# A change to a kernel

A Trainium2 kernel in raw Bass. Each change is traced through the code before it is run; then its result is given, and at the end why.

## The inputs

From the reference program:

~~~python
kernel_name = 'mk_flamingo_gated_d2_seqx_r4_1c288c'
~~~

The reference program's inputs, by name, type and shape:

~~~text
x: float32 [2, 512, 256]
ctx_768: float32 [2, 1024, 192]
mask_BxS2_bk0: bool [2, 1024]
g_xattn: float32 [2]
g_ffn: float32 [2]
L0_xattn_ln_x_g: float32 [192]
L0_xattn_ln_x_b: float32 [192]
L0_xattn_ln_l_g: float32 [256]
L0_xattn_ln_l_b: float32 [256]
L0_xattn_qn_g: float32 [64]
L0_xattn_kn_g: float32 [64]
L0_xattn_Wq: float32 [256, 256]
L0_xattn_Wkv: float32 [512, 192]
L0_xattn_Wlkv: float32 [512, 256]
L0_xattn_Wo: float32 [256, 256]
L0_xattn_bo: float32 [256]
L0_ffn_k0: bool [512, 1024]
L0_ffn_k1: bool [1024, 1024]
L0_ffn_k2: bool [1024, 256]
L0_ffn_s0: float32 []
L0_ffn_s1: float32 []
L0_ffn_s2: float32 []
L1_xattn_Wq: float32 [256, 1024]
L1_xattn_Wk: float32 [192, 1024]
L1_xattn_Wv: float32 [192, 1024]
L1_xattn_Wo: float32 [1024, 256]
L1_xattn_bo: float32 [256]
L1_ffn_gate_w: float32 [16, 256]
L1_ffn_gate_bias: float32 [16]
L1_ffn_w1: float32 [16, 192, 256]
L1_ffn_w2: float32 [16, 256, 192]
L1_ffn_w3: float32 [16, 192, 256]
L1_ffn_ws1: float32 [192, 256]
L1_ffn_ws2: float32 [256, 192]
L1_ffn_ws3: float32 [192, 256]
~~~

## The kernel

This version passes the check below. Parts that the changes do not touch are left out, as marked.

~~~python
from contextlib import ExitStack
import concourse.bass as bass
from concourse import mybir
from concourse.alu_op_type import AluOpType as ALU
F32 = mybir.dt.float32
F32R = mybir.dt.float32r
U8 = mybir.dt.uint8
U32 = mybir.dt.uint32
ACT = mybir.ActivationFunctionType
AX = mybir.AxisListType
P = 128
NB, S, D = 2, 512, 256
KT = D // P
TT = S // P
NCTX, DC = 1024, 192
DC1 = DC - P
CT = NCTX // P
DH = 64
# ... lines 19 to 22 left out
UNITS = 16
BLOCKS = UNITS // 2
# ... lines 25 to 28 left out
LN_EPS = 1e-5
SCALE = DH ** -0.5
BIG = 3.0e38
PROJ_BANKS = [0, 1, 3, 4, 0, 1, 3, 4, 2, 5, 3, 4, 2, 5]
# ... lines 33 to 38 stand in the diff
W1 = {"q": 0, "k": 512, "v": 1024, "wo": 1536}
W1_COLS = 2048
WE_COLS = 768
CHUNK = 1024
R_LN, R_W, R_XC = 0, 4096, 10240
R_AT = 2048
# ... lines 45 to 47 left out
CONST = ["ln_x_g0", "ln_x_g1", "ln_x_b0", "ln_x_b1", "ln_l_g0", "ln_l_g1", "ln_l_b0", "ln_l_b1",
# ... lines 49 to 55 left out
def program(nc, stack, x_d, ctx_d, ctxT_d, mask_d, cst_d, bo_d, gbias_d, w0_d, k0_d, k1_d, k2_d, w1_d,
            gw_d, we_d, eye_d, ones_d, iota_d, out_d, comb_d):
    def sb(name, shape, dt=F32):
        return stack.enter_context(nc.sbuf_tensor(name, shape, dt))
# ... lines 60 to 66 stand in the diff
    half_ones = sb("half_ones", [P, 2])
    tg = sb("tg", [P, 8])
    bo = sb("bo", [P, D])
    st6 = sb("st6", [P, 8, 6])
    mv = sb("mv", [P, 8, 2])
    rstd = sb("rstd", [P, 16])
    nmax = sb("nmax", [P, 8])
    sums = sb("sums", [P, 32])
    rr = sb("rr", [P, 128])
# ... lines 76 to 90 stand in the diff
            self.layer = layer
            nk = NK0 if layer == 0 else NK1
            self.nk, self.kt, self.ng, self.nb = nk, nk // P, nk // 512, nk // 512
            at = R_ATT0 if layer == 0 else R_ATT1
            def take(cols):
                nonlocal at
                at += cols
# ... lines 98 to 111 stand in the diff
            self.score = [PS[:, 3 * r:3 * r + self.nb, :].rearrange("p b n -> p (b n)") for r in range(2)]
        def turn(self, u, g_):
            if g_ == 0:
# ... lines 115 to 122 stand in the diff
    h1 = [R[:, 18432 + 8192 * j:18432 + 8192 * (j + 1)].rearrange("p (k n) -> p k n", k=MT) for j in range(2)]
    fw0 = R[:, 34816:36864].rearrange("p (k n) -> p k n", k=KT)
# ... lines 125 to 128 left out
    k0b = FA[:, 2560:3584].bitcast(U8).rearrange("p (k n) -> p k n", k=4)
# ... lines 130 to 138 left out
    gst = wst[:, 1536:1568]
    names = (
# ... lines 141 to 147 stand in the diff
        "gw_split gate_done gate_sig rt_comb rt_turned rt_copied e_split_in e_split_out g_done u_done e_comb e_silu e_full e_hi e_lo e_y "
        "out_ready dve_step act_step pool_step pool_free").split()
    s = {n: sem(n) for n in names}
    def first(eng, name, value):
        if not isinstance(value, int) or value > 0:
            eng.wait_ge(s[name], value)
    class Steps:
        def __init__(self, eng, name):
            self.eng, self.sem, self.base, self.n = eng, s[name], 0, 0
# ... lines 157 to 159 left out
        def wait(self):
            self.eng.wait_ge(self.sem, self.base + self.n)
    mm = nc.tensor.matmul
    eye_ap = eye[:, :]
# ... lines 164 to 175 left out
    def wpair(layer, name, kt, width, a, b, rows=P):
        lo, hi = wcol(layer, name, kt, width, a, b)
        return WH[0:rows, lo:hi], WL[0:rows, lo:hi]
    def context_passes(layer, name, width, a, b, xc, c, z, weights_first):
        w0, w1 = wpair(layer, name, 0, width, a, b), wpair(layer, name, 1, width, a, b)
        x0 = tuple(xc[j][:, 0, c:z] for j in range(2))
# ... lines 182 to 188 stand in the diff
        sp.sem_inc(s["f3_done"], AHEAD_F3)
        sp.sem_inc(s["e_y"], AHEAD_Y)
        sp.sem_inc(s["g_done"], AHEAD_G)
        sp.dma_start(x[:, 0:TT, :], x_d[0].rearrange("(t p) n -> p t n", p=P)).then_inc(s["x_in0"], 16)
        sp.dma_start(cst[:, 0:NC_], cst_d).then_inc(s["cst_in"], 16)
        sp.dma_start(eye[:, :], eye_d).then_inc(s["cst_in"], 16)
# ... lines 195 to 202 stand in the diff
        sp.dma_start(x[:, TT:2 * TT, :], x_d[1].rearrange("(t p) n -> p t n", p=P)).then_inc(s["x_in1"], 16)
# ... lines 204 to 221 stand in the diff
            kt, h = c // 2, c % 2
            for to in ((0,) if kt == 0 else (0, DC1)):
# ... lines 224 to 226 left out
        def ffn_load(m):
            sp.dma_start(k12b[:, m % 2, 0:FF], k1_d[m]).then_inc(s[f"k1_in{m % 2}"], 16)
            sp.dma_start(k12b[:, m % 2, FF:FF + D], k2_d[m]).then_inc(s[f"k1_in{m % 2}"], 16)
# ... lines 230 to 272 left out
    def _(pool):
        step = Steps(pool, "pool_step")
# ... lines 275 to 281 left out
        def copy_queries(L, C, count):
            name = "qk0_hi" if L.layer == 0 else "pj_hi"
            pool.wait_ge(s[name], count)
            for slot in range(HG):
                rows, other = halves[slot % 2]
                pool.sem_inc(s["pool_free"], 1)
                g.tensor_scalar(L.q[other, slot, :], L.q[rows, slot, :].bitcast(F32), 1.0, 0.0, ALU.mult,
# ... lines 289 to 295 stand in the diff
            last = split(WH[:, c * CHUNK:(c + 1) * CHUNK], WL[:, c * CHUNK:(c + 1) * CHUNK], src)
            if c == W0["kv"] // CHUNK + 1:
                step(last)
                step.wait()
                last = stack_low(W0["kv"] + 512, 512)
            last.then_inc(s["w0_split"], 1)
            if c == W0["kv"] // CHUNK + 1:
                pool.wait_ge(s["w0_split"], c + 1)
        for b in range(NB):
            pool.wait_ge(s["ln_xn"], 2 * b + 1)
            pool.wait_ge(s["bo_gated"], 1)
# ... lines 307 to 309 left out
            pool.wait_ge(s["cx_hi"], 4 * b + 4)
            pool.wait_ge(s["bo_added"], b + 1)
            g.tensor_scalar(XC0[0][DC1:P, 1, :], XC0[0][0:DC1, 1, :].bitcast(F32), 1.0, 0.0, ALU.mult,
# ... lines 313 to 320 stand in the diff
                pool.wait_ge(s["f3_done"], AHEAD_F3 + 2 * m - 2)
            step(g.tensor_scalar(fw1[:, m % 2].rearrange("p k n -> p (k n)"), k12b[:, m % 2, 0:FF], 2.0, -1.0, ALU.mult, ALU.add))
            step.wait()
            g.tensor_scalar(fw2[:, m % 2], k12b[:, m % 2, FF:FF + D], 2.0, -1.0, ALU.mult, ALU.add).then_inc(s["fw1_ready"], 1)
            if m == 1:
                for c in range(4):
                    kt, h = c // 2, c % 2
                    pool.wait_ge(s[f"ctxT_in{h}"], 16 if kt == 0 else 48)
                    cols = slice(1024 * h, 1024 * h + 1024)
                    split(XC1[0][:, kt, cols], XC1[1][:, kt, cols], FB[:, cols]).then_inc(s["xc_lo"], 1)
# ... lines 331 to 374 left out
        with pool.Fori(0, ET // 2) as i:
            for r in range(2):
# ... lines 377 to 379 left out
                g.tensor_scalar(ew[r][0][:, 0:512], est[:, r, 0:512], 1.0, 0.0, ALU.mult, ALU.add).then_inc(s["pool_step"], 1)
                pool.wait_ge(s["pool_step"], base + 4 * i + 2 * r + 1)
                g.tensor_tensor(ew[r][1][:, 0:512], est[:, r, 0:512], ew[r][0][:, 0:512].bitcast(F32),
                                ALU.subtract).then_inc(s["e_split_in"], 1)
                pool.wait_ge(s["e_y"], AHEAD_Y + 4 * i + 2 * r - 2)
                pool.sem_inc(s["pool_free"], 1)
                g.tensor_scalar(ew[r][0][:, 512:768], est[:, r, 512:768], 1.0, 0.0, ALU.mult, ALU.add).then_inc(s["pool_step"], 1)
                pool.wait_ge(s["pool_step"], base + 4 * i + 2 * r + 2)
                g.tensor_tensor(ew[r][1][:, 512:768], est[:, r, 512:768], ew[r][0][:, 512:768].bitcast(F32),
# ... lines 389 to 399 stand in the diff
            G0 = L.ng * UNITS * C if L.layer == 0 else 32 * C + 32
# ... lines 401 to 404 left out
            elif L.layer == 0 and u >= 2:
                pe.wait_ge(s["p_lo"], G0 + L.ng * (u - 2) + n + 1)
# ... lines 407 to 412 left out
        def attention(L, b, C, filler=None):
# ... lines 414 to 461 left out
        def out_rows(C):
            pe.wait_ge(s["rspread"], 2 * C + 2)
            for p in range(2):
                for qt in range(TT):
# ... lines 466 to 493 stand in the diff
            pe.wait_ge(s["w0_split"], 3)
            def square_sums(i):
                pe.wait_ge(s["qk0_sq"], 8 * b + i + 1)
# ... lines 497 to 500 left out
                last.then_inc(s["qk0_ss"], 1)
            lat = [(LNH0[:, kt, :], LNL0[:, kt, :]) for kt in range(KT)]
            for i in range(8):
                if i >= 4:
                    pe.wait_ge(s["qk0_sq"], 8 * b + i - 3)
                if i < 2:
                    passes = three([(wpair(0, "q", kt, 256, i * P, i * P + P), lat[kt]) for kt in range(KT)])
                else:
# ... lines 509 to 511 left out
                    else:
                        passes = three([(wpair(0, "lkv", kt, 512, p * P, p * P + P), lat[kt]) for kt in range(KT)])
                group(PS[:, i % 4, :], passes).then_inc(s["qk0_done"], 1)
# ... lines 515 to 521 stand in the diff
                    passes = context_passes(0, "kv", 512, 256, 512, XC0, t * P, t * P + P, False)
                else:
                    c = (t - CT) * P
# ... lines 525 to 530 stand in the diff
                pe.wait_ge(s["qk0_spread"], 8 * b + i + 1)
                for tt in range(TT):
# ... lines 533 to 549 stand in the diff
                pe.wait_ge(s["f_act"], j - 3)
            passes = [(fw0[:, kt, m * P:m * P + P], X[:, kt, h * 512:h * 512 + 512])
                      for kt in range(KT) for X in (LNH, LNL)]
# ... lines 553 to 559 stand in the diff
                pe.wait_ge(s["fw1_ready"], m + 1)
# ... lines 561 to 598 left out
        def heads(g_, more):
            for b in range(NB):
# ... lines 601 to 603 left out
                def next_projections(u):
# ... lines 605 to 608 left out
                    pe.wait_ge(s["expd"], UNITS * C + u)
# ... lines 610 to 614 left out
                if nxt:
                    project(1 - b, J1, range(6, 8))
                    first_scores(C + 1, J1, 0)
                    pe.wait_ge(s["at_norm"], 2 * C + 2)
# ... lines 619 to 625 stand in the diff
            if u == 0:
# ... lines 627 to 647 left out
        pe.wait_ge(s["x_att"], 4 + 4 * NG1)
        for b in range(NB):
            ln_turn(4 * NB + b + 1, LN_BANKS[b])
            pe.wait_ge(s["ln_lo"], 6 * NB + 2 * (b + 1))
        pe.wait_ge(s["gw_split"], 1)
        for t in range(NB * TT):
            c = t * P
            passes = three([((LNH[:, kt, c:c + P], LNL[:, kt, c:c + P]), (gw[0][:, kt, :], gw[1][:, kt, :]))
                            for kt in range(KT)])
# ... lines 657 to 663 stand in the diff
                                       eye_ap)
        last.then_inc(s["rt_turned"], 1)
        pe.wait_ge(s["rt_copied"], 2)
        def gate_up(j, tile, r, h):
# ... lines 668 to 670 left out
            for part in (1, 0):
                c = part * 256
                pairs = [((ew[r][0][:, c + kt * P:c + kt * P + P], ew[r][1][:, c + kt * P:c + kt * P + P]),
# ... lines 674 to 699 left out
    def _(act):
        a_ = nc.scalar.activation
        col = {n: cst[:, i:i + 1] for i, n in enumerate(CONST)}
        def ln_root(n, cols=TT):
            act.wait_ge(s["ln_var"], n)
            a_(rstd[:, 8:8 + cols], rstd[:, 0:cols], ACT.Sqrt).then_inc(s["ln_std"], 1)
        def ln_split(n, b, dst):
            act.wait_ge(s["ln_turned"], n)
            for kt in range(KT):
                a_(dst[:, kt, b * S:b * S + S], PS[:, LN_BANKS[b][kt], :], ACT.Copy).then_inc(s["ln_hi"], 1)
# ... lines 710 to 719 left out
        def attention(L, b, C, filler=None):
# ... lines 721 to 729 left out
            for u in range(UNITS + 3):
                if u >= 4 and u % 2 == 0:
                    out_copy(u // 2 - 2)
                if u < UNITS:
                    for g_ in range(L.ng):
                        G = G0 + L.ng * u + g_
                        act.wait_ge(s["turned"], G + 1)
                        if g_ == 0:
                            first(act, "pv_done", K0 + u // 2 - 1)
                        a_(L.pt[0][:, (u // 2) % 2, 4 * g_:4 * g_ + 4, (u % 2) * P:(u % 2) * P + P],
                           L.turn(u, g_).rearrange("p (t n) -> p t n", t=4), ACT.Copy).then_inc(s["p_hi"], 1)
                if u + 1 < UNITS:
# ... lines 742 to 798 stand in the diff
            a_(hf[:, j % 2, :], PS[:, j % 4, :], ACT.Relu, scale=tg[:, 4:5]).then_inc(s["f_act"], 1)
        with act.Fori(0, MT // 2) as i:
            for c in range(4):
                act.wait_ge(s["f2_done"], 4 * i + c + 1)
                act.wait_ge(s["f_lo"], 2 * MT + 4 * i + c - 1)
                a_(hf[:, c % 2, :], PS[:, c, :], ACT.Relu, scale=tg[:, 5:6]).then_inc(s["f_act"], 1)
        def project_hi(J0, jobs, order=range(14), banks=PROJ_BANKS):
            for n in jobs:
                j = order[n]
                act.wait_ge(s["pj_done"], J0 + n + 1)
                src = PS[:, banks[n], :]
# ... lines 810 to 819 left out
        def heads(g_, more):
            for b in range(NB):
# ... lines 822 to 824 left out
                def next_projections(u):
                    project_hi(J1, {UNITS: range(2), UNITS + 1: range(2, 4)}.get(u, ()))
                attention(L1, b, C, next_projections if nxt else None)
# ... lines 828 to 834 stand in the diff
        ln_root(3 * NB + 1)
# ... lines 836 to 849 left out
        with act.Fori(0, ET // 2) as i:
            for c in range(4):
                act.wait_ge(s["g_done"], AHEAD_G + 4 * i + c + 1)
                a_(silu[:, c % 2, :], PS[:, 2 * (c % 2), :], ACT.Silu).then_inc(s["e_silu"], 1)
                act.wait_ge(s["e_full"], 4 * i + c + 1)
                act.wait_ge(s["e_y"], AHEAD_Y + 4 * i + c - 1)
                a_(eh[:, c % 2, 0, :], hful[:, c % 2, :], ACT.Copy).then_inc(s["e_hi"], 1)
    @block.vector
    def _(dve):
        step = Steps(dve, "dve_step")
# ... lines 860 to 881 stand in the diff
            for kt in range(KT):
                dve.wait_ge(s["ln_hi"], 2 * (n - 1) + kt + 1)
                cols = slice(b * S, b * S + S)
                inc(v.tensor_tensor(LNL[:, kt, cols], PS[:, LN_BANKS[b][kt], :], LNH[:, kt, cols].bitcast(F32), ALU.subtract), "ln_lo")
# ... lines 886 to 897 left out
        def attention(L, b, C, filler=None):
            U0, K0 = UNITS * C, BLOCKS * C
            G0 = L.ng * UNITS * C if L.layer == 0 else 32 * C + 32
            def split(u):
                for g_ in range(L.ng):
                    dve.wait_ge(s["p_hi"], G0 + L.ng * u + g_ + 1)
                    hi, lo = (L.pt[j][:, (u // 2) % 2, 4 * g_:4 * g_ + 4, (u % 2) * P:(u % 2) * P + P] for j in range(2))
                    turned = L.turn(u, g_).rearrange("p (t n) -> p t n", t=4)
                    inc(v.tensor_tensor(lo, turned, hi.bitcast(F32), ALU.subtract), "p_lo")
# ... lines 907 to 914 left out
            def spread_sums():
# ... lines 916 to 919 left out
                for p in range(2):
                    for qh in range(2):
                        src = rr[:, 8 * p + 4 * qh:8 * p + 4 * qh + 4].rearrange("p (h q) -> p q h", h=2)
                        dst = FA[:, 512 * p + 256 * qh:512 * p + 256 * qh + 256].rearrange("p (q h c) -> p q h c", q=2, h=2)
# ... lines 924 to 938 left out
        def out_norm(L, C):
            dve.wait_ge(s["o_sum"], BLOCKS * C + BLOCKS)
# ... lines 941 to 950 stand in the diff
                dve.wait_ge(s["wo_done"], 2 * C + w + 1)
                xt = x[:, b * TT + 2 * w:b * TT + 2 * w + 2, :].rearrange("p t n -> p (t n)")
                inc(v.scalar_tensor_tensor(xt, PS[:, 6 + w, :], tg[:, L.layer:L.layer + 1], xt, ALU.mult, ALU.add), "x_att")
# ... lines 954 to 957 left out
        step(v.tensor_scalar(tg[:, 5:6], cst[:, s0 + 1:s0 + 2], 2.0, None, ALU.mult))
# ... lines 959 to 1016 stand in the diff
                c = 1792 + 512 * (i % 2)
# ... lines 1018 to 1023 stand in the diff
                if i < 8:
                    dve.wait_ge(s["qk0_rb"], 8 * b + i + 1)
                    gain = tg[:, 7:8] if i < 2 else cst[:, q_ + 1:q_ + 2]
                    raw = FA[:, 512 * i:512 * i + 512]
# ... lines 1028 to 1052 stand in the diff
            dve.wait_ge(s["f_hi"], j + 1)
# ... lines 1054 to 1059 stand in the diff
                dve.wait_ge(s["f3_done"], AHEAD_F3 + 4 * i + c - 1)
                ffn_split(2 * MT + 4 * i + c, c % 2, fh2[:, c % 2, 0, :], fh2[:, c % 2, 1, :])
        def x_update(gate, name, banks=range(4)):
# ... lines 1063 to 1068 left out
        def project_lo(J0, jobs, order=range(14), banks=PROJ_BANKS):
            for n in jobs:
                j = order[n]
                dve.wait_ge(s["pj_hi"], J0 + n + 1)
                src = PS[:, banks[n], :]
                if j < 6:
                    for h, (rows, other) in enumerate(halves):
# ... lines 1076 to 1078 left out
                        else:
                            p, cols = (j - 2) // 2, slice((j - 2) % 2 * 512, (j - 2) % 2 * 512 + 512)
# ... lines 1081 to 1086 left out
        def heads(g_, more):
            for b in range(NB):
# ... lines 1089 to 1096 left out
                out_norm(L1, C)
                if nxt:
# ... lines 1099 to 1105 stand in the diff
        dve.wait_ge(s["bo_in"], 32)
        inc(v.tensor_scalar(bo[:, :], bo[:, :], tg[:, 1:2], None, ALU.mult), "bo_gated")
# ... lines 1108 to 1112 left out
        dve.wait_ge(s["ln_turned"], 2 * NB)
# ... lines 1114 to 1271 left out
~~~

## The check

Each version is built for the chip and then run in the instruction-level simulator with its race detector on. The run must end, and the outputs must be finite and agree with the reference within bounds. A version can fail by a data race, a semaphore race, a deadlock, NaN or inf, wrong values, a read of memory that it has not written, or a refusal by the build. The simulator fills memory that was never written with NaN and refuses most reads of bytes that still belong to an earlier tile.

## Change 1, to the kernel above

~~~diff
--- before.py
+++ after.py
@@ -33,6 +33,7 @@
 AHEAD_F3, AHEAD_Y, AHEAD_G = 2, 4, 4
 FIRST_ORDER = [2, 3, 4, 5, 6, 7, 8, 9, 10, 11, 12, 13, 0, 1]
 FIRST_BANKS = [0, 1, 2, 3, 0, 1, 2, 3, 0, 1, 2, 3, 2, 3]
+CTX_BANKS = [3, 4, 2, 5]
 LN_BANKS = [(0, 1), (6, 7)]
 W0 = {"q": 0, "lkv": 512, "kv": 1536, "wo": 2560}
 W0_COLS = 3072
@@ -60,7 +61,6 @@
     def sem(name):
         return stack.enter_context(nc.semaphore(name))
     R = sb("R", [P, R_COLS], F32R)
-    zero = sb("zero", [P, P], F32R)
     x = sb("x", [P, NB * TT, D])
     eye = sb("eye", [P, P])
     cst = sb("cst", [P, 52])
@@ -76,15 +76,22 @@
     FA = sb("FA", [P, 4096])
     FB = sb("FB", [P, 2816])
     wst = sb("wst", [P, 2048])
+    xs = sb("xs", [P, 512])
+    mvc = sb("mvc", [P, 8, 2])
     LNH0 = R[:, R_LN:R_LN + 1024].rearrange("p (k n) -> p k n", k=KT)
     LNL0 = R[:, R_LN + 1024:R_LN + 2048].rearrange("p (k n) -> p k n", k=KT)
     LNH = R[:, R_LN:R_LN + 2048].rearrange("p (k n) -> p k n", k=KT)
     LNL = R[:, R_LN + 2048:R_LN + 4096].rearrange("p (k n) -> p k n", k=KT)
     XC0 = [R[:, R_XC + 2048 * j:R_XC + 2048 * (j + 1)].rearrange("p (k n) -> p k n", k=2) for j in range(2)]
     XC1 = [R[:, R_XC + 4096 * j:R_XC + 4096 * (j + 1)].rearrange("p (k n) -> p k n", k=2) for j in range(2)]
+    zero = R[:, 9728:9728 + P]
     WH = R[:, R_W:R_W + W0_COLS]
     WL = R[:, R_W + W0_COLS:R_W + 2 * W0_COLS]
-    xn = FA[:, 1536:2560].rearrange("p (t n) -> p t n", t=TT)
+    xn = [FA[:, 1536 + D * t:1536 + D * (t + 1)] for t in range(TT)]
+    early = [wst[:, 1536:1792], wst[:, 1792:2048], xs[:, 0:256], xs[:, 256:512]]
+    ctx_v = [buf[:, 0:CT * DC].rearrange("p (t n) -> p t n", t=CT) for buf in (FA, wst)]
+    ctx_aff = [[FB[:, 1792 + 512 * kt:2304 + 512 * kt] for kt in range(2)],
+               [FA[:, 1024 + 512 * kt:1536 + 512 * kt] for kt in range(2)]]
     PS = stack.enter_context(nc.psum_tensor("PS", [P, 8, 512], F32))
     class Attention:
         def __init__(self, layer):
@@ -98,14 +105,14 @@
                 return R[:, at - cols:at]
             self.q = take(HG * 512).rearrange("p (j n) -> p j n", j=HG)
             self.k = take(HG * nk).rearrange("p (j n) -> p j n", j=HG)
-            self.q_lo = (take(1024) if layer == 1 else R[:, R_LN:R_LN + 1024]).rearrange("p (j n) -> p j n", j=2)
+            self.q_lo = (take(1024) if layer == 1 else R[:, R_AT:R_AT + 1024]).rearrange("p (j n) -> p j n", j=2)
             self.v = take(self.kt * 512).rearrange("p (t h c) -> p t h c", h=HG, c=P)
             self.pt = [take(2 * self.kt * 256).rearrange("p (r t n) -> p r t n", r=2, t=self.kt) for _ in range(2)]
             if layer == 1:
-                self.at = [take(1024).rearrange("p (j n) -> p j n", j=2) for _ in range(2)]
+                self.at = [[take(1024).rearrange("p (j n) -> p j n", j=2) for _ in range(2)]] * NB
             else:
-                self.at = [R[:, R_AT + 1024 * j:R_AT + 1024 * (j + 1)].rearrange("p (j n) -> p j n", j=2)
-                           for j in range(2)]
+                self.at = [[R[:, at_b + 1024 * j:at_b + 1024 * (j + 1)].rearrange("p (j n) -> p j n", j=2)
+                            for j in range(2)] for at_b in (R_AT, R_XC)]
             self.probs = FA[:, 0:2 * nk].rearrange("p (r n) -> p r n", r=2)
             self.tmp = FA[:, 3072:3584].rearrange("p (r n) -> p r n", r=2)
             self.wo = (W0 if layer == 0 else W1)["wo"]
@@ -115,8 +122,14 @@
                 return PS[:, 6, :]
             return PS[:, 2, :] if self.layer == 1 else PS[:, 3 * (u % 2) + g_, :]
     L0, L1 = Attention(0), Attention(1)
+    halves = [(slice(0, DH), slice(DH, P)), (slice(DH, P), slice(0, DH))]
     def key_block(i):
         return (i, slice(0, 512)) if i < 2 else ((i - 2) // 3, slice((i - 2) % 3 * 512, (i - 2) % 3 * 512 + 512))
+    def key_low(eng, i, h):
+        (rows, other), (p, cols) = halves[h], key_block(i)
+        lo = L0.q_lo[rows, p, cols] if i < 2 else L0.k[other, 2 * p + h, cols]
+        hi = (L0.q if i < 2 else L0.k)[rows, 2 * p + h, cols]
+        return eng.tensor_tensor(lo, FA[rows, 512 * i:512 * i + 512], hi.bitcast(F32), ALU.subtract)
     maskbias = FB[:, 0:NK0]
     mask8 = FB[:, NK0:NK0 + 256].bitcast(U8)
     at32 = FB[:, 1792:2816].rearrange("p (j n) -> p j n", j=2)
@@ -141,7 +154,7 @@
         "x_in0 x_in1 ctx_in mask_in cst_in bo_in w0_in0 w0_in1 w1_in k0_in k1_in0 k1_in1 ctxT_in0 ctxT_in1 gw_in we_in0 we_in1 comb_in0 comb_in1 "
         "comb_out stores zeroed gates bo_gated bo_added w0_split maskbias_ready "
         "ln_var ln_std ln_xn ln_turned ln_aff ln_hi ln_lo cx_var cx_std cx_xn cx_turned cx_aff cx_hi cx_lo "
-        "qk0_done qk0_raw qk0_sq qk0_ss qk0_norm qk0_rr qk0_spread qk0_rb qk0_scaled qk0_hi qk0_lo v0_done v0_hi v0_lo "
+        "qk0_done qk0_raw qk0_sq qk0_ss qk0_norm qk0_rr qk0_spread qk0_rb qk0_scaled qk0_hi qk0_lo qk0_lo_pool v0_done v0_hi v0_lo "
         "scored maxed expd turned p_hi p_lo pv_done o_tmp o_sum rsum rspread rbc at_norm at_hi at_lo wo_done x_att "
         "q_twice cx_twice pj_done pj_hi pj_lo w1q_split w1o_split xc_hi xc_lo "
         "fw0_ready fw1_ready f1_done f2_done f_act f_hi f_lo f3_done x_ffn "
@@ -182,7 +195,6 @@
         pairs = [(w0[0], x0[0]), (w0[1], x0[0]), (w0[0], x0[1]),
                  (w1[0], xc[0][:, 1, c:z]), (w1[0][0:DC1], xc[1][0:DC1, 1, c:z])]
         return pairs if weights_first else [(x_, w) for w, x_ in pairs]
-    halves = [(slice(0, DH), slice(DH, P)), (slice(DH, P), slice(0, DH))]
     block = stack.enter_context(nc.Block())
     @block.sync
     def _(sp):
@@ -195,8 +207,7 @@
         sp.dma_start(cst[:, 20:36], gbias_d.partition_broadcast(P)).then_inc(s["cst_in"], 16)
         sp.dma_start(cst[:, 36:52], iota_d.partition_broadcast(P)).then_inc(s["cst_in"], 16)
         sp.dma_start(half_ones[:, :], ones_d).then_inc(s["cst_in"], 16)
-        ctx_v = FA[:, 0:CT * DC].rearrange("p (t n) -> p t n", t=CT)
-        sp.dma_start(ctx_v, ctx_d[0].rearrange("(t p) n -> p t n", p=P)).then_inc(s["ctx_in"], 16)
+        sp.dma_start(ctx_v[0], ctx_d[0].rearrange("(t p) n -> p t n", p=P)).then_inc(s["ctx_in"], 16)
         sp.dma_start(wst[:, 0:CHUNK], w0_d[:, 0:CHUNK]).then_inc(s["w0_in0"], 16)
         sp.dma_start(wst[:, CHUNK:2 * CHUNK], w0_d[:, CHUNK:2 * CHUNK]).then_inc(s["w0_in1"], 16)
         sp.dma_start(mask8, mask_d[0:1, :].partition_broadcast(P)).then_inc(s["mask_in"], 16)
@@ -204,18 +215,17 @@
         sp.dma_start(bo[:, :], bo_d[0:1, :].partition_broadcast(P)).then_inc(s["bo_in"], 16)
         sp.wait_ge(s["w0_split"], 1)
         sp.dma_start(wst[:, 0:CHUNK], w0_d[:, 2 * CHUNK:3 * CHUNK]).then_inc(s["w0_in0"], 16)
+        sp.wait_ge(s["w0_split"], 3)
+        sp.dma_start(ctx_v[1], ctx_d[1].rearrange("(t p) n -> p t n", p=P)).then_inc(s["ctx_in"], 16)
         sp.wait_ge(s["maskbias_ready"], 1)
         sp.dma_start(mask8, mask_d[1:2, :].partition_broadcast(P)).then_inc(s["mask_in"], 16)
-        sp.wait_ge(s["o_sum"], BLOCKS)
-        sp.wait_ge(s["rbc"], 2)
-        sp.dma_start(ctx_v, ctx_d[1].rearrange("(t p) n -> p t n", p=P)).then_inc(s["ctx_in"], 16)
         sp.wait_ge(s["bo_added"], NB)
         sp.dma_start(bo[:, :], bo_d[1:2, :].partition_broadcast(P)).then_inc(s["bo_in"], 16)
-        sp.wait_ge(s["w0_split"], 3)
-        sp.dma_start(wst[:, 0:W1_COLS], w1_d[0]).then_inc(s["w1_in"], 16)
-        sp.wait_ge(s["rbc"], 4)
+        sp.wait_ge(s["turned"], 2 * UNITS * L0.ng)
         sp.wait_ge(s["o_sum"], 2 * BLOCKS)
         sp.dma_start(k0b, k0_d.rearrange("(k p) n -> p k n", p=P)).then_inc(s["k0_in"], 16)
+        sp.wait_ge(s["ln_turned"], NB + 1)
+        sp.dma_start(wst[:, 0:W1_COLS], w1_d[0]).then_inc(s["w1_in"], 16)
         sp.wait_ge(s["x_att"], 4)
         sp.wait_ge(s["maxed"], 2 * UNITS)
         def context_load(c):
@@ -289,7 +299,6 @@
                                 ALU.add).then_inc(s["q_twice"], 1)
                 pool.wait_ge(s["q_twice"], HG * C + slot + 1)
             pool.sem_inc(s["pool_free"], 1)
-        g.memset(zero[:, :].bitcast(F32), 0.0).then_inc(s["zeroed"], 1)
         for c in range(W0_COLS // CHUNK):
             pool.wait_ge(s[f"w0_in{c % 2}"], 16 * (c // 2 + 1))
             src = wst[:, (c % 2) * CHUNK:(c % 2) * CHUNK + CHUNK]
@@ -313,8 +322,13 @@
                             ALU.add).then_inc(s["cx_twice"], 1)
             pool.wait_ge(s["cx_twice"], b + 1)
             copy_queries(L0, b, 8 * b + 2)
+            for i in range(8):
+                pool.wait_ge(s["qk0_hi"], 8 * b + i + 1)
+                key_low(g, i, 1).then_inc(s["qk0_lo_pool"], 1)
+                pool.wait_ge(s["qk0_lo_pool"], 8 * b + i + 1)
         pool.wait_ge(s["at_lo"], 4)
         pool.wait_ge(s["wo_done"], 4)
+        g.memset(zero.bitcast(F32), 0.0).then_inc(s["zeroed"], 1)
         for m in range(MT):
             pool.wait_ge(s[f"k1_in{m % 2}"], 32 * (m // 2 + 1))
             if m >= 2:
@@ -389,11 +403,11 @@
                                 ALU.subtract).then_inc(s["e_split_out"], 1)
     @block.tensor
     def _(pe):
-        def ln_turn(n, banks=(0, 1)):
+        def ln_turn(n, banks, tokens=xn):
             pe.wait_ge(s["ln_xn"], n)
             for kt in range(KT):
                 for t in range(TT):
-                    last = nc.tensor.transpose(PS[:, banks[kt], t * P:t * P + P], xn[:, t, kt * P:kt * P + P], eye_ap)
+                    last = nc.tensor.transpose(PS[:, banks[kt], t * P:t * P + P], tokens[t][:, kt * P:kt * P + P], eye_ap)
             last.then_inc(s["ln_turned"], 1)
         def scores(L, C, u, n):
             U0 = UNITS * C
@@ -466,28 +480,29 @@
                     c = 512 * p + P * qt
                     last = mm(PS[:, 2 + 3 * p, qt * P:qt * P + P], FA[:, c:c + P], eye_ap, start=True, stop=True)
                 last.then_inc(s["rbc"], 1)
-        def out_project(L, C):
+        def out_project(L, b, C):
             pe.wait_ge(s["at_lo"], 2 * C + 2)
             for w in range(2):
                 for e in range(2):
                     tt = 2 * w + e
-                    pairs = [(tuple(L.at[j][:, p, tt * P:tt * P + P] for j in range(2)),
+                    pairs = [(tuple(L.at[b][j][:, p, tt * P:tt * P + P] for j in range(2)),
                               (WH[:, L.wo + p * D:L.wo + p * D + D], WL[:, L.wo + p * D:L.wo + p * D + D]))
                              for p in range(2)]
                     last = group(PS[:, 6 + w, e * D:e * D + D], three(pairs))
                 last.then_inc(s["wo_done"], 1)
         pe.wait_ge(s["cst_in"], 80)
+        def context_turn(b, gg):
+            pe.wait_ge(s["cx_xn"], b + 1)
+            for kt in range(2):
+                rows = P if kt == 0 else DC1
+                for t in range(4):
+                    last = nc.tensor.transpose(PS[0:rows, CTX_BANKS[2 * gg + kt], t * P:t * P + P],
+                                               ctx_v[b][:, 4 * gg + t, kt * P:kt * P + rows], eye_ap)
+                last.then_inc(s["cx_turned"], 1)
+        ln_turn(2, LN_BANKS[0])
+        context_turn(0, 0)
+        context_turn(0, 1)
         for b in range(NB):
-            ln_turn(2 * b + 2)
-            pe.wait_ge(s["cx_xn"], b + 1)
-            ctx_v = FA[:, 0:CT * DC].rearrange("p (t n) -> p t n", t=CT)
-            for gg in range(2):
-                for kt in range(2):
-                    rows = P if kt == 0 else DC1
-                    for t in range(4):
-                        last = nc.tensor.transpose(PS[0:rows, 2 + 2 * gg + kt, t * P:t * P + P],
-                                                   ctx_v[:, 4 * gg + t, kt * P:kt * P + rows], eye_ap)
-                    last.then_inc(s["cx_turned"], 1)
             pe.wait_ge(s["ln_lo"], 2 * b + 2)
             pe.wait_ge(s["cx_lo"], 4 * b + 4)
             pe.wait_ge(s["cx_twice"], b + 1)
@@ -515,7 +530,7 @@
                 if i >= 1:
                     square_sums(i - 1)
             square_sums(7)
-            for t in range(L0.kt):
+            def value_tile(t):
                 if t >= 3:
                     pe.wait_ge(s["v0_lo"], 12 * b + t - 2)
                 if t < CT:
@@ -525,6 +540,8 @@
                     passes = three([((LNH0[:, kt, c:c + P], LNL0[:, kt, c:c + P]), wpair(0, "lkv", kt, 512, 256, 512))
                                     for kt in range(KT)])
                 group(PS[:, 5 + t % 3, 0:256], passes).then_inc(s["v0_done"], 1)
+            for t in range(3):
+                value_tile(t)
             for i in range(8):
                 if i >= 4:
                     pe.wait_ge(s["qk0_scaled"], 8 * b + i - 3)
@@ -533,17 +550,28 @@
                     c = 1792 + 512 * (i % 2) + tt * P
                     last = mm(PS[:, i % 4, tt * P:tt * P + P], FB[:, c:c + P], eye_ap, start=True, stop=True)
                 last.then_inc(s["qk0_rb"], 1)
+                value_tile(3 + i)
+            value_tile(11)
             pe.wait_ge(s["qk0_lo"], 8 * b + 8)
+            pe.wait_ge(s["qk0_lo_pool"], 8 * b + 8)
             pe.wait_ge(s["v0_lo"], 12 * b + 12)
             attention(L0, b, b)
+            pe.wait_ge(s["expd"], UNITS * (b + 1))
+            pe.wait_ge(s["p_lo"], L0.ng * UNITS * (b + 1))
+            ln_turn(2 * NB + b if b == 0 else 2 * NB + 1, LN_BANKS[0], early)
+            if b == 0:
+                context_turn(1, 0)
             out_rows(b)
-            out_project(L0, b)
-        pe.wait_ge(s["x_att"], 4)
-        for b in range(NB):
-            ln_turn(2 * NB + b + 1, LN_BANKS[b])
+            if b == 0:
+                pe.wait_ge(s["at_norm"], 2)
+                context_turn(1, 1)
+            out_project(L0, b, b)
         pe.wait_ge(s["fw0_ready"], KT)
         for j in range(2 * MT):
             h, m = j // MT, j % MT
+            if j == 4:
+                pe.wait_ge(s["x_att"], 4)
+                ln_turn(2 * NB + 2, LN_BANKS[1])
             if m == 0:
                 pe.wait_ge(s["ln_lo"], 2 * NB + 2 * (h + 1))
             if j >= 4:
@@ -553,7 +581,7 @@
             group(PS[:, j % 4, :], passes).then_inc(s["f1_done"], 1)
         pe.wait_ge(s["zeroed"], 1)
         for w in range(4):
-            last = mm(PS[:, 4 + w, :], zero[:, :], LNH[:, 0, 0:512], start=True, stop=False, skip_group_check=True)
+            last = mm(PS[:, 4 + w, :], zero, LNH[:, 0, 0:512], start=True, stop=False, skip_group_check=True)
         pe.wait_ge(s["f_lo"], 2 * MT)
         def ffn2(j, m, r, h):
             if h == 0:
@@ -619,7 +647,7 @@
                     project(1 - b, J1, range(8, 14))
                 if b == 0:
                     pe.wait_ge(s["w1o_split"], g_ + 1)
-                out_project(L1, C)
+                out_project(L1, b, C)
                 if nxt:
                     first_scores(C + 1, J1, 1)
         def first_scores(C, J1, u):
@@ -657,7 +685,7 @@
             last = group(PS[:, 2, t * E:t * E + E], passes)
         last.then_inc(s["gate_done"], 1)
         for w in range(4):
-            last = mm(PS[:, 4 + w, :], zero[:, :], LNH[:, 0, 0:512], start=True, stop=False, skip_group_check=True)
+            last = mm(PS[:, 4 + w, :], zero, LNH[:, 0, 0:512], start=True, stop=False, skip_group_check=True)
         pe.wait_ge(s["rt_comb"], 1)
         for t in range(NB * TT):
             last = nc.tensor.transpose(PS[0:E, t // TT, (t % TT) * P:(t % TT) * P + P], wst[:, 1600 + t * E:1600 + t * E + E],
@@ -742,57 +770,84 @@
                     exp(L, C, u + 1)
                 elif filler:
                     filler(u)
-        def out_hi(L, C):
+        def out_hi(L, b, C):
             for p in range(2):
                 act.wait_ge(s["at_norm"], 2 * C + p + 1)
-                a_(L.at[0][:, p, :], at32[:, p, :], ACT.Copy).then_inc(s["at_hi"], 1)
+                a_(L.at[b][0][:, p, :], at32[:, p, :], ACT.Copy).then_inc(s["at_hi"], 1)
         act.wait_ge(s["cst_in"], 80)
         a_(tg[:, 0:4], cst[:, CONST.index("gx0"):CONST.index("gx0") + 4], ACT.Tanh).then_inc(s["gates"], 1)
-        for b in range(NB):
-            ln_root(2 * b + 1)
+        def context_root(b):
             act.wait_ge(s["cx_var"], b + 1)
             a_(rr[:, CT:2 * CT], rr[:, 0:CT], ACT.Sqrt).then_inc(s["cx_std"], 1)
-            ln_root(2 * b + 2)
+        def latents(b):
             act.wait_ge(s["ln_turned"], b + 1)
+            first(act, "o_sum", BLOCKS * b)
             for kt in range(KT):
-                first(act, "qk0_lo", 8 * b)
-                a_(FA[:, 2560 + 512 * kt:3072 + 512 * kt], PS[:, kt, :], ACT.Identity,
-                   bias=col[f"ln_l_b{kt}"], scale=col[f"ln_l_g{kt}"]).then_inc(s["ln_aff"], 1)
-                a_(LNH0[:, kt, :], PS[:, kt, :], ACT.Identity,
-                   bias=col[f"ln_l_b{kt}"], scale=col[f"ln_l_g{kt}"]).then_inc(s["ln_hi"], 1)
-            for i in range(4):
-                gg, kt = i // 2, i % 2
-                rows = P if kt == 0 else DC1
-                act.wait_ge(s["cx_turned"], 4 * b + i + 1)
-                first(act, "cx_lo", 4 * b + i - 1)
-                src = PS[0:rows, 2 + 2 * gg + kt, :]
-                gain = dict(bias=col[f"ln_x_b{kt}"][0:rows], scale=col[f"ln_x_g{kt}"][0:rows])
-                a_(FB[0:rows, 1792 + 512 * kt:2304 + 512 * kt], src, ACT.Identity, **gain).then_inc(s["cx_aff"], 1)
-                a_(XC0[0][0:rows, kt, gg * 512:gg * 512 + 512], src, ACT.Identity, **gain).then_inc(s["cx_hi"], 1)
+                gain = dict(bias=col[f"ln_l_b{kt}"], scale=col[f"ln_l_g{kt}"])
+                a_(FA[:, 2560 + 512 * kt:3072 + 512 * kt], PS[:, kt, :], ACT.Identity, **gain).then_inc(s["ln_aff"], 1)
+                a_(LNH0[:, kt, :], PS[:, kt, :], ACT.Identity, **gain).then_inc(s["ln_hi"], 1)
+        def context(b, i):
+            gg, kt = i // 2, i % 2
+            rows = P if kt == 0 else DC1
+            act.wait_ge(s["cx_turned"], 4 * b + i + 1)
+            first(act, "cx_lo", 4 * b + i - 1)
+            src = PS[0:rows, CTX_BANKS[i], :]
+            gain = dict(bias=col[f"ln_x_b{kt}"][0:rows], scale=col[f"ln_x_g{kt}"][0:rows])
+            a_(ctx_aff[b][kt][0:rows, :], src, ACT.Identity, **gain).then_inc(s["cx_aff"], 1)
+            a_(XC0[0][0:rows, kt, gg * 512:gg * 512 + 512], src, ACT.Identity, **gain).then_inc(s["cx_hi"], 1)
+        ln_root(1)
+        context_root(0)
+        ln_root(2)
+        latents(0)
+        for i in range(4):
+            context(0, i)
+        for b in range(NB):
             for i in range(8):
                 act.wait_ge(s["qk0_done"], 8 * b + i + 1)
                 a_(FA[:, 512 * i:512 * i + 512], PS[:, i % 4, :], ACT.Copy).then_inc(s["qk0_raw"], 1)
                 first(act, "qk0_ss", 8 * b + i - 1)
                 a_(FB[:, 1792 + 512 * (i % 2):2304 + 512 * (i % 2)], PS[:, i % 4, :], ACT.Square).then_inc(s["qk0_sq"], 1)
+                if i == 1 and b == 0:
+                    ln_root(3)
+                    context_root(1)
+                elif i == 5 and b == 0:
+                    ln_root(4)
+                elif i == 1:
+                    ln_root(2 * NB + 1)
             act.wait_ge(s["qk0_ss"], 8 * b + 8)
             a_(rr[:, 64:128], PS[:, 4, 0:64], ACT.Sqrt).then_inc(s["qk0_norm"], 1)
-            for t in range(L0.kt):
+            def value_hi(t):
                 act.wait_ge(s["v0_done"], 12 * b + t + 1)
                 a_(L0.v[:, t, :, 0:DH], PS[:, 5 + t % 3, 0:256].rearrange("p (h c) -> p h c", h=HG),
                    ACT.Copy).then_inc(s["v0_hi"], 1)
+            for t in range(3):
+                value_hi(t)
             for i in range(8):
+                value_hi(3 + i)
                 act.wait_ge(s["qk0_scaled"], 8 * b + i + 1)
                 p, cols = key_block(i)
                 for h, (rows, other) in enumerate(halves):
                     last = a_((L0.q if i < 2 else L0.k)[rows, 2 * p + h, cols], FA[rows, 512 * i:512 * i + 512], ACT.Copy)
                 last.then_inc(s["qk0_hi"], 1)
+            value_hi(11)
             act.wait_ge(s["qk0_lo"], 8 * b + 8)
+            act.wait_ge(s["qk0_lo_pool"], 8 * b + 8)
             attention(L0, b, b)
-            out_hi(L0, b)
-        for b in range(NB):
-            ln_root(2 * NB + b + 1)
-            ln_split(NB + b + 1, b, LNH)
+            if b == 0:
+                latents(1)
+                context(1, 0)
+                context(1, 1)
+            else:
+                ln_split(NB + 1, 0, LNH)
+            out_hi(L0, b, b)
+            if b == 0:
+                context(1, 2)
+                context(1, 3)
         for j in range(2 * MT):
+            if j == 2:
+                ln_root(2 * NB + 2)
+            elif j == 6:
+                ln_split(NB + 2, 1, LNH)
             act.wait_ge(s["f1_done"], j + 1)
             if j >= 2:
                 act.wait_ge(s["f_lo"], j - 1)
@@ -828,7 +883,7 @@
                 if nxt:
                     project_hi(J1, range(4, 10))
                     exp(L1, C + 1, 0)
-                out_hi(L1, C)
+                out_hi(L1, b, C)
                 if nxt:
                     project_hi(J1, range(10, 14))
         project_hi(0, range(4), FIRST_ORDER, FIRST_BANKS)
@@ -860,22 +915,37 @@
         v = nc.vector
         def inc(ins, name):
             ins.then_inc(s[name], 1)
-        def norm(n, b, src):
-            for t in range(TT):
+        def statistics(src, tiles, means, var, inv):
+            for t in range(tiles):
                 last = v.bn_stats(st6[:, t, :], src(t))
             step(last)
             step.wait()
-            for t in range(TT):
-                last = v.bn_aggr(mv[:, t, :], st6[:, t, :])
+            for t in range(tiles):
+                last = v.bn_aggr(means[:, t, :], st6[:, t, :])
             step(last)
             step.wait()
-            step(v.tensor_scalar(rstd[:, 4:8], mv[:, 0:TT, 1], LN_EPS, None, ALU.add))
+            step(v.tensor_scalar(var, means[:, 0:tiles, 1], LN_EPS, None, ALU.add))
             step.wait()
-            inc(v.reciprocal(rstd[:, 0:TT], rstd[:, 4:8]), "ln_var")
+            return v.reciprocal(inv, var)
+        def norm_statistics(src):
+            inc(statistics(src, TT, mv, rstd[:, 4:8], rstd[:, 0:TT]), "ln_var")
+        def norm_apply(n, src, dst=xn):
             dve.wait_ge(s["ln_std"], n)
             for t in range(TT):
-                last = v.tensor_scalar(xn[:, t, :], src(t), mv[:, t, 0:1], rstd[:, 8 + t:9 + t], ALU.subtract, ALU.mult)
+                last = v.tensor_scalar(dst[t], src(t), mv[:, t, 0:1], rstd[:, 8 + t:9 + t], ALU.subtract, ALU.mult)
             inc(last, "ln_xn")
+        def norm(n, b, src, dst=xn):
+            norm_statistics(src)
+            norm_apply(n, src, dst)
+        def context_statistics(b):
+            dve.wait_ge(s["ctx_in"], 16 * (b + 1))
+            inc(statistics(lambda t: ctx_v[b][:, t, :], CT, mvc, rr[:, 2 * CT:3 * CT], rr[:, 0:CT]), "cx_var")
+        def context_apply(b):
+            dve.wait_ge(s["cx_std"], b + 1)
+            for t in range(CT):
+                last = v.tensor_scalar(ctx_v[b][:, t, :], ctx_v[b][:, t, :], mvc[:, t, 0:1], rr[:, CT + t:CT + t + 1],
+                                       ALU.subtract, ALU.mult)
+            inc(last, "cx_xn")
         def x_tiles(b):
             return lambda t: x[:, b * TT + t, :]
         def split_norm(n, b):
@@ -941,10 +1011,10 @@
             for p in range(2):
                 dve.wait_ge(s["rbc"], 2 * C + p + 1)
                 inc(v.tensor_tensor(at32[:, p, :], PS[:, 2 + 3 * p, :], at32[:, p, :], ALU.mult), "at_norm")
-        def out_lo(L, C):
+        def out_lo(L, b, C):
             for p in range(2):
                 dve.wait_ge(s["at_hi"], 2 * C + p + 1)
-                inc(v.tensor_tensor(L.at[1][:, p, :], at32[:, p, :], L.at[0][:, p, :].bitcast(F32), ALU.subtract), "at_lo")
+                inc(v.tensor_tensor(L.at[b][1][:, p, :], at32[:, p, :], L.at[b][0][:, p, :].bitcast(F32), ALU.subtract), "at_lo")
         def out_add(L, b, C):
             first(dve, "x_att", 2 * C)
             for w in range(2):
@@ -959,58 +1029,61 @@
         step(v.tensor_tensor(tg[:, 6:7], cst[:, s0 + 2:s0 + 3], tg[:, 2:3], ALU.mult))
         q_ = CONST.index("qn")
         step(v.tensor_scalar(tg[:, 7:8], cst[:, q_:q_ + 1], SCALE, None, ALU.mult))
-        ctx_v = FA[:, 0:CT * DC].rearrange("p (t n) -> p t n", t=CT)
-        for b in range(NB):
-            dve.wait_ge(s[f"x_in{b}"], 16)
-            norm(2 * b + 1, b, x_tiles(b))
-            if b == 0:
-                dve.wait_ge(s["bo_in"], 16)
-                inc(v.tensor_scalar(bo[:, :], bo[:, :], tg[:, 0:1], None, ALU.mult), "bo_gated")
-            dve.wait_ge(s["ctx_in"], 16 * (b + 1))
-            for t in range(CT):
-                last = v.bn_stats(st6[:, t, :], ctx_v[:, t, :])
-            step(last)
-            dve.wait_ge(s["ln_xn"], 2 * b + 1)
-            step.wait()
-            for t in range(CT):
-                last = v.bn_aggr(mv[:, t, :], st6[:, t, :])
-            step(last)
-            step.wait()
-            step(v.tensor_scalar(rr[:, 2 * CT:3 * CT], mv[:, :, 1], LN_EPS, None, ALU.add))
-            step.wait()
-            inc(v.reciprocal(rr[:, 0:CT], rr[:, 2 * CT:3 * CT]), "cx_var")
-            dve.wait_ge(s["cx_std"], b + 1)
-            for t in range(CT):
-                last = v.tensor_scalar(ctx_v[:, t, :], ctx_v[:, t, :], mv[:, t, 0:1], rr[:, CT + t:CT + t + 1],
-                                       ALU.subtract, ALU.mult)
-            inc(last, "cx_xn")
-            dve.wait_ge(s["cx_xn"], b + 1)
-            norm(2 * b + 2, b, lambda t: xn[:, t, :])
+        def latents_lo(b):
+            for kt in range(KT):
+                dve.wait_ge(s["ln_hi"], 2 * b + kt + 1)
+                inc(v.tensor_tensor(LNL0[:, kt, :], FA[:, 2560 + 512 * kt:3072 + 512 * kt],
+                                    LNH0[:, kt, :].bitcast(F32), ALU.subtract), "ln_lo")
+        def context_lo(b, i):
+            gg, kt = i // 2, i % 2
+            rows = P if kt == 0 else DC1
+            cols = slice(gg * 512, gg * 512 + 512)
+            dve.wait_ge(s["cx_hi"], 4 * b + i + 1)
+            inc(v.tensor_tensor(XC0[1][0:rows, kt, cols], ctx_aff[b][kt][0:rows, :],
+                                XC0[0][0:rows, kt, cols].bitcast(F32), ALU.subtract), "cx_lo")
+        def mask_bias(b):
             dve.wait_ge(s["mask_in"], 16 * (b + 1))
             step(v.tensor_scalar(maskbias[:, 0:NCTX], mask8, BIG, -BIG, ALU.mult, ALU.add))
             step(v.memset(maskbias[:, NCTX:NK0], 0.0))
             step.wait()
             inc(v.tensor_copy(nmax[:, 4:5], maskbias[:, 0:1]), "maskbias_ready")
-            for kt in range(KT):
-                dve.wait_ge(s["ln_hi"], 2 * b + kt + 1)
-                inc(v.tensor_tensor(LNL0[:, kt, :], FA[:, 2560 + 512 * kt:3072 + 512 * kt],
-                                    LNH0[:, kt, :].bitcast(F32), ALU.subtract), "ln_lo")
-            for i in range(4):
-                gg, kt = i // 2, i % 2
-                rows = P if kt == 0 else DC1
-                cols = slice(gg * 512, gg * 512 + 512)
-                dve.wait_ge(s["cx_hi"], 4 * b + i + 1)
-                inc(v.tensor_tensor(XC0[1][0:rows, kt, cols], FB[0:rows, 1792 + 512 * kt:2304 + 512 * kt],
-                                    XC0[0][0:rows, kt, cols].bitcast(F32), ALU.subtract), "cx_lo")
+        dve.wait_ge(s["x_in0"], 16)
+        norm(1, 0, x_tiles(0))
+        context_statistics(0)
+        dve.wait_ge(s["ln_xn"], 1)
+        norm_statistics(lambda t: xn[t])
+        context_apply(0)
+        norm_apply(2, lambda t: xn[t])
+        dve.wait_ge(s["bo_in"], 16)
+        inc(v.tensor_scalar(bo[:, :], bo[:, :], tg[:, 0:1], None, ALU.mult), "bo_gated")
+        mask_bias(0)
+        latents_lo(0)
+        for i in range(4):
+            context_lo(0, i)
+        for b in range(NB):
+            if b == 0:
+                dve.wait_ge(s["x_in1"], 16)
+                dve.wait_ge(s["w0_split"], 3)
+                norm_statistics(x_tiles(1))
+                context_statistics(1)
+                norm_apply(3, x_tiles(1), early)
+                dve.wait_ge(s["ln_xn"], 3)
+                norm_statistics(lambda t: early[t])
+                context_apply(1)
+                norm_apply(4, lambda t: early[t], early)
+            else:
+                dve.wait_ge(s["x_att"], 2)
+                dve.wait_ge(s["ln_turned"], NB)
+                norm(2 * NB + 1, 0, x_tiles(0), early)
             dve.wait_ge(s["qk0_norm"], b + 1)
             step(v.tensor_scalar(rr[:, 64:128], rr[:, 64:128], 1e-8, None, ALU.max))
             step.wait()
             inc(v.reciprocal(rr[:, 0:64], rr[:, 64:128]), "qk0_rr")
-            for t in range(L0.kt):
+            dve.wait_ge(s["qk0_rr"], b + 1)
+            def value_lo(t):
                 dve.wait_ge(s["v0_hi"], 12 * b + t + 1)
                 inc(v.tensor_tensor(L0.v[:, t, :, DH:P], PS[:, 5 + t % 3, 0:256].rearrange("p (h c) -> p h c", h=HG),
                                     L0.v[:, t, :, 0:DH].bitcast(F32), ALU.subtract), "v0_lo")
-            dve.wait_ge(s["qk0_rr"], b + 1)
             def spread(i):
                 if i >= 2:
                     dve.wait_ge(s["qk0_rb"], 8 * b + i - 1)
@@ -1018,6 +1091,8 @@
                 inc(v.tensor_copy(FB[:, c:c + 512].rearrange("p (n c) -> p n c", c=DH),
                                   rr[:, 8 * i:8 * i + 8].unsqueeze(2).to_broadcast([P, 8, DH])), "qk0_spread")
             spread(0)
+            for t in range(3):
+                value_lo(t)
             for i in range(8 + 1):
                 if i + 1 < 8:
                     spread(i + 1)
@@ -1028,25 +1103,29 @@
                     inc(v.scalar_tensor_tensor(raw, raw, gain, PS[:, i % 4, :], ALU.mult, ALU.mult), "qk0_scaled")
                 if i >= 1:
                     dve.wait_ge(s["qk0_hi"], 8 * b + i)
-                    p, cols = key_block(i - 1)
-                    for h, (rows, other) in enumerate(halves):
-                        lo = L0.q_lo[rows, p, cols] if i <= 2 else L0.k[other, 2 * p + h, cols]
-                        hi = (L0.q if i <= 2 else L0.k)[rows, 2 * p + h, cols]
-                        last = v.tensor_tensor(lo, FA[rows, 512 * (i - 1):512 * i], hi.bitcast(F32), ALU.subtract)
-                    inc(last, "qk0_lo")
+                    inc(key_low(v, i - 1, 0), "qk0_lo")
+                value_lo(3 + i)
             dve.wait_ge(s["bo_added"], b + 1)
             attention(L0, b, b)
+            if b == 0:
+                latents_lo(1)
+                context_lo(1, 0)
+                context_lo(1, 1)
+            else:
+                split_norm(NB + 1, 0)
             out_norm(L0, b)
-            out_lo(L0, b)
+            out_lo(L0, b, b)
+            if b == 0:
+                context_lo(1, 2)
+                context_lo(1, 3)
+                mask_bias(1)
+            else:
+                dve.wait_ge(s["k0_in"], 16)
+                for kt in range(KT):
+                    inc(v.tensor_tensor(fw0[:, kt, :], k0b[:, kt, :], k0b[:, KT + kt, :], ALU.subtract), "fw0_ready")
             out_add(L0, b, b)
         dve.wait_ge(s["x_att"], 4)
-        for b in range(NB):
-            if b:
-                dve.wait_ge(s["ln_turned"], NB + b)
-            norm(2 * NB + b + 1, b, x_tiles(b))
-            dve.wait_ge(s["k0_in"], 16)
-            inc(v.tensor_tensor(fw0[:, b, :], k0b[:, b, :], k0b[:, KT + b, :], ALU.subtract), "fw0_ready")
-            split_norm(NB + b + 1, b)
+        norm(2 * NB + 2, 1, x_tiles(1))
         def ffn_split(j, r, hi, lo):
             dve.wait_ge(s["f_act"], j + 1)
             inc(v.tensor_copy(hi, hf[:, r, :]), "f_hi")
@@ -1054,6 +1133,8 @@
             inc(v.tensor_tensor(lo, hf[:, r, :], hi.bitcast(F32), ALU.subtract), "f_lo")
         for j in range(2 * MT):
             h, m = j // MT, j % MT
+            if j == 6:
+                split_norm(NB + 2, 1)
             ffn_split(j, j % 2, h1[0][:, m, h * 512:h * 512 + 512], h1[1][:, m, h * 512:h * 512 + 512])
         with dve.Fori(0, MT // 2) as i:
             for c in range(4):
@@ -1099,7 +1180,7 @@
                     project_lo(J1, range(6, 8))
                     maximum(L1, C + 1, 0)
                     project_lo(J1, range(8, 10))
-                out_lo(L1, C)
+                out_lo(L1, b, C)
                 if nxt:
                     project_lo(J1, range(10, 14))
                 out_add(L1, b, C)
~~~

### Trace

1. The diff, hunk by hunk.
- Constants: `CTX_BANKS = [3, 4, 2, 5]`.
- Buffers: `zero` leaves its own tensor for `R[:, 9728:9856]`. New `xs` (512 columns) and `mvc`. `xn` becomes a list, `early` lies in `wst[1536:2048]` and `xs`, `ctx_v[1]` in `wst[0:1536]`, `ctx_aff[1]` in FA 1024:2048.
- Attention: layer 0 `q_lo` at R 2048:3072, `at` per batch at R 2048 and 10240.
- `key_low`, semaphore `qk0_lo_pool`: Pool does half h=1, DVE half h=0.
- sync: the second `ctx_in` load moves up behind `w0_split` 3; k0 and w1 waits change.
- Pool: `zero` memset after `wo_done` 4; the eight `key_low` calls.
- PE: transposes for batch 1 and the FFN norms moved into attention tails; value tiles interleaved; `ln_turn` at FFN trip 4.
- ACT and DVE: matching reorder; batch 1 statistics during batch 0 projections.

2. Space. R_COLS is left out. Layer 0 attention takes 2048+6144+6144+12288 = 26624 columns; if it starts right after XC0, at 14336, R ends at 40960 columns, 163840 bytes. x 8192, FA 16384, FB 11264, wst 8192, and the small tensors 2776 without `zero` make 210648. `xs` and `mvc` add 2112: 212760, below about 212,800 (about 208 KiB). On that reading it fits, with `zero` removed.

3. `zero` at R 9728 is WL column 2560, the low half of layer 0 `wo`. Pool waits `wo_done` 4 before the memset and PE waits `zeroed` 1. W1's WL ends at 7168+2048 = 9216. The printed layouts do not overwrite it; the place of `ew` is left out.

4. `wst`. Chunks 0 and 2 use 0:1024, chunk 1 uses 1024:2048. Both the second ctx load and DVE's writes to `early` wait for `w0_split` 3, reached when all three splits have read. w1 is loaded after `ln_turned` 3, the transposes of the last `early`. The memory is ordered.

5. Layer 0 tails. Before `ln_turn` into banks 0 and 1, PE waits for `expd` and `p_lo` in full. `context_turn(1, 0)` uses 3 and 4, covered by the same waits. `out_rows` writes 2 and 5; `context_turn(1, 1)` writes those after `at_norm` 2. FA 2560:3584 is written by `latents(1)` after `o_sum` 8 and `ln_turned` 2, so probs and tmp are spent. FA 1024:2048 misses the sums at FA 0:1024. Closed.

6. Could batch 1 value tiles overwrite banks 6 and 7 before DVE's `out_add(L0, 0, 0)` reads them? PE's `ln_lo` 4 and `cx_lo` 8 both come before `out_add` on DVE, so they do not help. But ACT at i=1 of batch 1 runs `ln_root(5)`, which needs `ln_var` 5, issued after `dve.wait_ge(s["x_att"], 2)`. PE's `square_sums(7)` needs `qk0_sq` 16, later on ACT. That closes it.

7. Value interleave. First trip: DVE spread 0 and 1, value_lo 0 to 2; PE rb 1, value_tile(3) needs `v0_lo` 1; ACT value_hi(3), then qk0_hi 1; DVE value_lo(3). Middle, i=4: PE needs `qk0_scaled` 1 and, for tile 7, `v0_lo` 5, given by value_lo(4) at i=1. Last: tile 11 needs `v0_lo` 9, from value_lo(8) at i=5; DVE at i=8 takes value_lo(11). No cycle.

8. `key_low` on Pool reads FA and q/k in SBUF with inputs in the same rows, after `qk0_hi`. ACT and PE both wait for `qk0_lo_pool` 8b+8 before attention reuses FA. Batch 1's `q_lo` write lands where batch 0's `at` was; PE finished that `out_project` before `qk0_done` 9, which leads to `qk0_hi`. Ordered.

9. Statistics in batch 0: ACT waits at i=1 for `ln_var` 3 and `cx_var` 2, at i=5 for `ln_var` 4. DVE needs `w0_split` 3, `x_in1`, `ctx_in` 32, `ln_std` and `cx_std`, so both move on. `mvc` keeps the context means apart from `mv`. rr 8:16 is read by `context_apply(1)` before DVE itself writes rr 0:64.

10. FFN: PE trip 4 waits `x_att` 4 and `ln_xn` 6; DVE's `norm(6)` precedes its loop, needing ACT's `ln_root` at trip 2, which follows only trips 0 and 1. ACT trip 6 needs `ln_turned` 4; DVE trip 6 needs `ln_hi`. PE trip 8 needs `ln_lo` 8. No cycle. `fw0` is written after `rbc` 4, so P is spent. `hf`'s place is left out, so its overlap with `xn` in FA 1536:2560 cannot be settled.

11. DMA semaphores with the new sync order. `mask_in`: the second load waits `maskbias_ready` 1, after DVE's first wait. `bo_in`: the second waits `bo_added` 2. `w0_in0`: the second waits `w0_split` 1, which followed Pool's wait on 16. And `ctx_in`? Both loads do `.then_inc(s["ctx_in"], 16)`; DVE waits `dve.wait_ge(s["ctx_in"], 16 * (b + 1))`, 16 for batch 0. The second is now issued after `sp.wait_ge(s["w0_split"], 3)` only.

12. Does `w0_split` 3 imply that the first context load has landed, or that DVE passed its wait? Pool's printed weight loop waits for `w0_in0`, `w0_in1`, its own steps and `w0_split`. It needs neither `ctx_in` nor any DVE product; `ln_xn` and `bo_gated` are waited on only after the loop. Sync's earlier lines wait only for `w0_split` 1. The `maskbias_ready` wait, which would have implied the first context, follows the new load.

13. Does the shared queue order the two? The Trainium skill's DMA page says completion is not FIFO per issuing engine, and that two DMAs in flight on one semaphore can let a wait pass before the first has landed, since the second's engines add to the count. So `ctx_in` >= 16 can be met by a mixture, and `context_statistics(0)` could read FA 0:1536 partly unwritten. The removed waits, `o_sum` BLOCKS and `rbc` 2, were what kept the second load behind DVE's first wait.

14. Ranking: the shared `ctx_in` count is met first, at `context_statistics(0)`, near the start, and the missing order holds on every schedule. The possible `hf` overlap is later and unproven. No memory clash or cycle was found elsewhere. The forecast is a semaphore race on `ctx_in`.

Verdict before the run: it fails with a semaphore race (chance of passing: 13 in 100).

### Result

The version passed the check.

## Why change 1 passed

A near version failed with a data race:

~~~text
RaceCondition: Single-core race (core 0)
READ(R) without proper synchronization with prior op WRITE(R) which is Pool instruction #22, but this READ is only synchronized with Pool instructions through #17.
Prior Instruction I-263 :  PL TensorTensor wait:S[qk0_hi]>=1 out=[dt.float32r@R_set+2621440:[[40960, 64], [1, 512]]] in=[dt.float32@FA_set+262144:[[4096, 64], [1, 512]], dt.float32@R_set+2636288:[[40960, 64], [1, 512]]] op=AluOpType.subtract  update:S[qk0_lo_pool]++1
[cut]
~~~

From that version to this one:

~~~diff
--- before.py
+++ after.py
@@ -106,5 +106,5 @@
             self.q = take(HG * 512).rearrange("p (j n) -> p j n", j=HG)
             self.k = take(HG * nk).rearrange("p (j n) -> p j n", j=HG)
-            self.q_lo = (take(1024) if layer == 1 else R[:, R_LN:R_LN + 1024]).rearrange("p (j n) -> p j n", j=2)
+            self.q_lo = (take(1024) if layer == 1 else R[:, R_AT:R_AT + 1024]).rearrange("p (j n) -> p j n", j=2)
             self.v = take(self.kt * 512).rearrange("p (t h c) -> p t h c", h=HG, c=P)
             self.pt = [take(2 * self.kt * 256).rearrange("p (r t n) -> p r t n", r=2, t=self.kt) for _ in range(2)]
~~~

The easiest place to break was the new interleaving. PE now runs `value_tile(3 + i)` inside the `qk0_rb` loop, so tiles 8 to 11, which read `LNH0` and `LNL0`, come after the first `key_low` writes. `LNH0` is R columns 0:1024. PE waits for `qk0_lo` and `qk0_lo_pool` only after `value_tile(11)`.

The line that keeps this safe is `R[:, R_AT:R_AT + 1024]`: `q_lo` now occupies columns 2048:3072, outside both latent buffers. Batch 0's `at` takes that place only after its scores. Batch 1 writes `q_lo` there after `out_project`, and its own `at` moves to `R_XC`.

The near version kept `q_lo` at `R_LN`. Its message names a Pool write at offset 2621440 = 64 × 40960: partition 64, column 0, inside `LNH0`, by the first `key_low`. The unordered reader is cut; it is likely a PE matmul of a late value tile. The rule, from code and message: a buffer's last reads must be ordered before its reuse, or the new data must be kept at other addresses, as here. In the earlier kernel all value tiles were issued before the scaling loop that led to these writes.

The simulator did not object to `ctx_in`. No chip run is shown.

The trace in hindsight. Step 14 went wrong: "the missing order holds on every schedule". Steps 11 to 13 are right that no printed wait puts DVE's first `ctx_in` wait before the second load. The Trainium skill's DMA page supports the danger of two in-flight DMAs sharing a semaphore. But that danger needs part of the first load still pending while the second's engines finish; in the printed code the second is issued only after three later-issued weight loads have landed and been split. The same page says that a completion increment lands only after every earlier write from its SDMA engine. If each of these 128-partition loads uses all 16 engines, as the page's rule gives, a full `w0_in0` count implies that the first context load had already landed. So the mixture that step 13 claims does not follow, and neither does step 14's certainty. Step 13 also overstates the removed waits: in the old order the second context load came after the `maskbias_ready` wait as well.

Step 8 checked `q_lo` against batch 0's `at` but never against `LNH0`, the conflict its new address avoids. Step 7 counted the value tiles only for a cycle, although `c = (t - CT) * P` with `LNH0[:, kt, c:c + P]` shows their late reads.

To carry over. When a loop of readers is moved later among writes to aliased buffers, list every buffer it still reads and check each alias against it. For a shared DMA semaphore, check first whether the earlier load can still be pending when the later one is issued.
